# Rebalancing PSUM evacuation between ScalarE and VectorE, and moving weight sums and output staging later in the CIN kernel

A Trainium2 kernel in raw Bass, reviewed for correctness before it was run.

## The reference

~~~python
import numpy as np
import jax
import jax.numpy as jnp
def _softmax(x, axis=-1):
    return jax.nn.softmax(x, axis=axis)
def _gelu(x):
    return jax.nn.gelu(x, approximate=True)
def _silu(x):
    return jax.nn.silu(x)
def _sigmoid(x):
    return jax.nn.sigmoid(x)
def _layernorm(x, axis=-1, eps=1e-05):
    m = jnp.mean(x, axis=axis, keepdims=True)
    v = jnp.var(x, axis=axis, keepdims=True)
    return (x - m) / jnp.sqrt(v + eps)
def _scatter_add(tgt, idx, src, axis=0):
    return tgt.at[idx].add(src)
def _segment_sum(src, seg, n):
    return jax.ops.segment_sum(src, seg, n)
kernel_name = 'mk_rec_standalone_d1_rec_r8_6adf0b'
def setup_inputs(seed: int=0):
    np.random.seed(seed)
    _w = jnp.asarray
    def _rec_inputs():
        import jax
        import jax.numpy as jnp
        _rk = jax.random.key(seed)
        r_x = -0.000611745 + 1.00059 * jax.random.normal(jax.random.fold_in(_rk, 1), (512, 39, 64), jnp.float32)
        return r_x
    r_x = _rec_inputs()
    def _L0_rec_setup():
        import jax, jax.numpy as jnp
        import numpy as np
        B, M, D = (1024, 39, 64)
        H1, H2 = (128, 128)
        def _cin_forward(x, Ws):
            x0 = x
            h = x
            outs = []
            for W in Ws:
                h = jnp.einsum('bid,bjd,ijh->bhd', x0, h, W)
                outs.append(h)
            out = jnp.concatenate(outs, axis=1)
            return out.sum(axis=-1)
        key = jax.random.key(seed)
        kx, k0, k1 = jax.random.split(key, 3)
        x = jax.random.normal(kx, (B, M, D), dtype=jnp.float32)
        W0 = jax.random.uniform(k0, (M, M, H1), minval=-0.05, maxval=0.05, dtype=jnp.float32)
        W1 = jax.random.uniform(k1, (M, H1, H2), minval=-0.05, maxval=0.05, dtype=jnp.float32)
        return {'x': x, 'W0': W0, 'W1': W1}
    _L0_rec_all = _L0_rec_setup()
    _L0_rec_in = {k: v for k, v in _L0_rec_all.items() if k in ('W0', 'W1')}
    del _L0_rec_all
    return {'r_x': r_x, 'L0_rec_W0': _L0_rec_in['W0'], 'L0_rec_W1': _L0_rec_in['W1']}
def reference(r_x, L0_rec_W0, L0_rec_W1):
    import jax
    import jax.numpy as jnp
    def _L0_rec_ref(x, W0, W1):
        import jax, jax.numpy as jnp
        import numpy as np
        B, M, D = (1024, 39, 64)
        H1, H2 = (128, 128)
        def _cin_forward(x, Ws):
            x0 = x
            h = x
            outs = []
            for W in Ws:
                h = jnp.einsum('bid,bjd,ijh->bhd', x0, h, W)
                outs.append(h)
            out = jnp.concatenate(outs, axis=1)
            return out.sum(axis=-1)
        return _cin_forward(x, (W0, W1))
    y = _L0_rec_ref(r_x, L0_rec_W0, L0_rec_W1)
    return y
_drawn_inputs = setup_inputs
def setup_inputs(seed=0):
    import zlib
    import numpy as np
    out = dict(_drawn_inputs(seed))
    spreads = {}
    factors = {}
    for name, (base, spread) in spreads.items():
        noise = np.random.default_rng([zlib.crc32(name.encode()), seed]).standard_normal(out[name].shape)
        drawn = base * np.exp(spread * noise) if base else spread * noise
        out[name] = jnp.asarray(drawn.astype(out[name].dtype))
    for name, factor in factors.items():
        out[name] = (out[name] * factor).astype(out[name].dtype)
    return out
~~~

## The kernel before

This version passed the check below.

~~~python
from contextlib import ExitStack
import concourse.bass as bass
from concourse import mybir
F32 = mybir.dt.float32
ALU = mybir.AluOpType
ONE = 20
PLACES = 40
H0 = list(range(20))
H1 = list(range(21, 40))
N0 = list(range(8))
P0 = list(range(8, 20))
P1 = list(range(21, 32))
N1 = list(range(32, 40))
ROWS = 32
ROW0 = (8, 0)
LIST = 230
SLOTS = 115
EXTRAS = 10
OWN = SLOTS - EXTRAS
X_MAIN = 9
X_N1 = 58
X_N0 = 68
X_WORDS = 78
X_PLACES = list(range(11, 20)) + list(range(40)) + list(range(21, 30)) + N1 + [32, 33] + N0 + [0, 1]
COPIES = 20
FOREIGN = list(range(EXTRAS, EXTRAS + 20))
def lists():
    first = [(i, (i - 9 + k) % 20) for i in range(20) for k in range(10)] + [(10 + i, i) for i in range(10)]
    second = [(21 + i, 21 + (i + k) % 19) for i in range(19) for k in range(10)]
    copies = [(20 + i, ONE) for i in range(COPIES)]
    near = [[[(n + i, n + (i + k) % 8) for i in range(8)] + [(n + i, n + i + 4) for i in range(k, k + 2)]
             for k in (0, 2)] for n in (0, 32)]
    first = near[1][0] + first + near[1][1]
    second = copies[:EXTRAS] + near[0][0] + near[0][1] + second + copies[EXTRAS:]
    assert len(first) == len(second) == LIST
    return first, second
def slot_pairs():
    first, second = lists()
    last = LIST - EXTRAS
    return [first[:SLOTS], second[:SLOTS], first[last:] + first[SLOTS:last], second[last:] + second[SLOTS:last]]
def v_tables():
    names = [("A0", l) for l in H0] + [("AN", l) for l in H0]
    names += [("B0", l) for l in H1] + [("BN", l) for l in H1] + [("BX", l) for l in N0]
    return {name: i for i, name in enumerate(names)}
def terms(which, pair):
    table = v_tables()
    a, b = pair
    both = [(a, b)] if a == b else [(a, b), (b, a)]
    if which and a in N0:
        return [(table["BX", l], m) for l, m in both]
    kept = P1 if which else P0
    return [(table["AB"[which] + ("0" if m in kept else "N"), l], m) for l, m in both]
V_ROWS = len(v_tables())
ONES = [[(0, ONE - 8, 1, EXTRAS, 105), (1, 0, 20, 1, 1)], [(2, ONE - 8, 1, EXTRAS, 105), (1, 0, 20, 2, 1)],
        [(3, ONE, 1, EXTRAS, 105), (1, 0, 20, 3, 1)], [(1, ONE, 1, FOREIGN[-1] + 1, 85), (1, 0, 20, 4, 2)],
        [(1, 0, 20, 6, 4)], [(3, 0, 20, 0, 5)], [(3, 0, 20, 5, 5)]]
NEAR = [[(0, 24, 8, 0, EXTRAS), (2, 24, 8, 0, 2)], [(2, 24, 8, 2, 8), (2, 24, 8, 0, 1)]]
MOVES = sum(len(pieces) for pieces in ONES + NEAR)
def height(pieces):
    return sum(rows * slots for _, _, rows, _, slots in pieces)
def near_rows(pair_of):
    seen, chunks = set(), []
    for pieces in NEAR:
        rows = []
        for quarter, row, count, slot, slots in pieces:
            for c in N1:
                for a, b in pair_of[quarter][slot:slot + slots]:
                    product = tuple(sorted((a, b, c)))
                    rows.append(None if product in seen else product)
                    seen.add(product)
        chunks.append(rows)
    return chunks
IN_BANK = 4
TURNS = -(-OWN // IN_BANK) + 1
NEAR_TURN = 19
NEAR_STRIPS = [(0, 0, 0), (0, 1, 1), (0, 2, 2), (1, 0, 1), (1, 1, 3)]
def first_slot(k):
    return EXTRAS + IN_BANK * (k - (k > NEAR_TURN))
def own_slots(k):
    return [] if k == NEAR_TURN else range(first_slot(k), min(first_slot(k) + IN_BANK, SLOTS))
def mixed_order(pair_of):
    waiting = [[] for _ in range(4)]
    for quarter, steps in enumerate(waiting):
        for k in range(TURNS):
            if k == NEAR_TURN:
                for i, (chunk, _, strip) in enumerate(NEAR_STRIPS):
                    if strip == quarter:
                        steps += [[k, V_ROWS + len(N1) * i + n, chunk, N1[n], 1] for n in range(len(N1))]
                continue
            of = [terms(quarter % 2, pair_of[quarter][j]) for j in own_slots(k)]
            first = len(steps)
            for t in range(2):
                for place, some in enumerate(of):
                    if t >= len(some):
                        continue
                    row, m = some[t]
                    last = steps[-1] if len(steps) > first else None
                    if last and last[1] == row and last[2] + last[4] == place and last[3] + last[4] == m:
                        last[4] += 1
                    else:
                        steps.append([k, row, place, m, 1])
    free, now, order = [0] * 4, 0, []
    while any(waiting):
        behind = min(steps[0][0] for steps in waiting if steps)
        quarter = min((q for q in range(4) if waiting[q] and waiting[q][0][0] <= behind + 1),
                      key=lambda q: (max(free[q], now), -sum(step[4] for step in waiting[q])))
        k, row, place, m, count = waiting[quarter].pop(0)
        order.append((k, quarter, row, place, m, count))
        now = max(free[quarter], now)
        free[quarter] = now + count
    return order
def cin_kernel(nc: bass.Bass, x: bass.AP, u_list: bass.AP, w1: bass.AP, v_first: bass.AP, v_second: bass.AP,
               w0_ones: bass.AP, v_near: bass.AP, out: bass.AP):
    P, ALL_PAIRS, _ = x.shape
    HID = w1.shape[0]
    HALF = P // 2
    PAIRS = 32
    UNIT = 8
    GROUP = 4
    B = 2 * PAIRS
    BATCHES = ALL_PAIRS // PAIRS
    BATCH_UNITS = PAIRS // UNIT
    UNITS = ALL_PAIRS // UNIT
    GROUPS = ALL_PAIRS // GROUP
    BATCH_GROUPS = PAIRS // GROUP
    BANK = 512
    PROD_RING = 4
    X_RING = 6
    PROD = UNIT * 2 * LIST
    XU = UNIT * X_WORDS
    WORDS = 53120
    DIRECT = HID // 8
    PIECES = 16
    PIECE = HID // PIECES
    W1_LOADS = [(0, 1), (1, 2), (2, 4), (4, 8), (8, 16)]
    assert IN_BANK == BANK // HID
    NEAR_WORDS = len(NEAR_STRIPS) * len(N1) * ROWS
    CHUNKS = len(ONES) + len(NEAR)
    ITEMS = SLOTS - EXTRAS + CHUNKS
    ctx = ExitStack()
    with ctx:
        def sem(name):
            return ctx.enter_context(nc.semaphore(name))
        arena = ctx.enter_context(nc.sbuf_tensor("arena", [P, WORDS], F32))
        psum = ctx.enter_context(nc.psum_tensor("psum", [P, 8 * BANK], F32))
        used = [0]
        def take(words):
            at = used[0]
            used[0] += words
            assert used[0] <= WORDS
            return at
        def view(start, *dims, rows=(0, P)):
            return bass.AP(arena, rows[0] * WORDS + start, [[WORDS, rows[1] - rows[0]]] + [[s, n] for s, n in dims])
        def bank_view(start, *dims, rows=(0, P)):
            return bass.AP(psum, rows[0] * 8 * BANK + start,
                           [[8 * BANK, rows[1] - rows[0]]] + [[s, n] for s, n in dims])
        c0 = take(OWN * HID)
        s0 = [take(SLOTS * B) for _ in range(2)]
        take(EXTRAS * B)
        prod0 = take(PROD_RING * PROD)
        x0 = take(X_RING * XU)
        w0_ones0 = take(len(ONES) * HID)
        c_near0 = take(len(NEAR) * HID)
        mask0 = take(1)
        apart0 = take(2 * CHUNKS * B)
        stage0 = take(2 * HID)
        out_sb0 = take(2 * HID)
        v0 = apart0
        v_near0 = v0 + V_ROWS * ROWS
        assert v_near0 + NEAR_WORDS <= WORDS
        v_second0 = s0[0]
        w0_ones_second0 = v_second0 + V_ROWS * ROWS
        v_near_second0 = w0_ones_second0 + len(ONES) * HID
        assert v_near_second0 + NEAR_WORDS <= s0[1]
        w1_0 = s0[1] + EXTRAS * B
        u0 = w1_0 + PLACES * HID
        u_raw0 = u0 + 4 * OWN
        zeros0 = prod0
        assert u_raw0 + 8 * OWN <= prod0
        u_loaded = [sem(f"u_loaded{i}") for i in range(2)]
        zeros_ready = sem("zeros_ready")
        u_ready = sem("u_ready")
        w1_loaded = [sem(f"w1_loaded{i}") for i in range(len(W1_LOADS))]
        v_loaded = sem("v_loaded")
        v_ready = sem("v_ready")
        out1_loaded = sem("out1_loaded")
        out1_ready = sem("out1_ready")
        mask_cleared = sem("mask_cleared")
        mask_ready = sem("mask_ready")
        direct_filled = sem("direct_filled")
        direct_copied = sem("direct_copied")
        direct_moved = sem("direct_moved")
        near_loaded = sem("near_loaded")
        near_ready = sem("near_ready")
        mixed_filled = sem("mixed_filled")
        c_added = sem("c_added")
        x_loaded = [sem(f"x_loaded{i}") for i in range(X_RING)]
        prod_ready = sem("prod_ready")
        filled = sem("filled")
        emptied = sem("emptied")
        apart_moved = [sem(f"apart_moved{i}") for i in range(2)]
        batch_done = sem("batch_done")
        staged = sem("staged")
        out_ready = sem("out_ready")
        out_stored = sem("out_stored")
        PAIR_OF = slot_pairs()
        def mixed_bank(k):
            return k if k < 8 else k % 4
        COUPLES = [4, 6, 0]
        def couple(g):
            return g % 2 if g < BATCH_GROUPS else (g - BATCH_GROUPS) % 3
        def last_user(g):
            earlier = [e for e in range(g) if couple(e) == couple(g)]
            return earlier[-1] if earlier else None
        SUMS_BEHIND = {9: 0, 14: 1, 18: 2, 23: 3}
        PRODUCTS_BEHIND = {8: 2, 13: 3, 18: 4, 23: 5}
        BY_DVE = [2, 5, 8, 11]
        def direct_by_dve(groups):
            return sum(i < groups for i in BY_DVE)
        def direct_by_act(groups):
            return groups - direct_by_dve(groups)
        def direct_part(i, odd, q):
            return (view(c0 + 8 * i + odd, (HID, OWN), (4, 2), (2, 2), rows=(HALF * q, HALF * q + HALF)),
                    bank_view(i % 4 * 2 * BANK + 2 * OWN * q, (2, OWN), (BANK, 2), (1, 2),
                              rows=(HALF * odd, HALF * odd + HALF)))
        def move_apart(engine, n, first_piece, step):
            i = 0
            for chunk, pieces in enumerate(ONES + NEAR):
                at = 0
                for quarter, row, rows, slot, slots in pieces:
                    first = ROWS * quarter + row
                    if quarter >= 2 and slot < EXTRAS:
                        slot += SLOTS
                    if i % step == first_piece:
                        engine.dma_start(view(apart0 + (CHUNKS * (n % 2) + chunk) * B, (1, B), rows=(at, at + rows * slots)),
                                         view(s0[n % 2] + slot * B, (B, slots), (1, B), rows=(first, first + rows)))\
                            .then_inc(apart_moved[n % 2], 16)
                    at += rows * slots
                    i += 1
        block = ctx.enter_context(nc.Block())
        @block.sync
        def _(sp):
            def load_x(u):
                sp.dma_start(view(x0 + u % X_RING * XU, (X_WORDS, UNIT), (1, X_WORDS)),
                             x[:, u * UNIT:(u + 1) * UNIT, :]).then_inc(x_loaded[u % X_RING], 16)
            def load_w1(i):
                words = PLACES * PIECE
                p0, p1 = W1_LOADS[i]
                sp.dma_start(view(w1_0 + p0 * words, (words, p1 - p0), (1, words)), w1[:, p0:p1, :])\
                    .then_inc(w1_loaded[i], 16)
            def load_u(which):
                sp.dma_start(view(u_raw0 + 4 * which * OWN, (1, 4 * OWN)), u_list[which]).then_inc(u_loaded[which], 16)
            load_u(0)
            load_w1(0)
            load_u(1)
            load_w1(1)
            sp.wait_ge(u_loaded[1], 16)
            for i in range(2, len(W1_LOADS)):
                load_w1(i)
            sp.wait_ge(w1_loaded[3], 16)
            sp.dma_start(view(v0, (1, V_ROWS * ROWS)), v_first).then_inc(v_loaded, 16)
            sp.dma_start(view(v_second0, (1, V_ROWS * ROWS)), v_second).then_inc(v_loaded, 16)
            sp.wait_ge(w1_loaded[-1], 16)
            for u in range(BATCH_UNITS):
                load_x(u)
            sp.dma_start(view(w0_ones0, (1, len(ONES) * HID)), w0_ones[0]).then_inc(out1_loaded, 16)
            sp.dma_start(view(w0_ones_second0, (1, len(ONES) * HID)), w0_ones[1]).then_inc(out1_loaded, 16)
            for half, at in enumerate((v_near0, v_near_second0)):
                sp.dma_start(view(at, (1, NEAR_WORDS)), v_near[half]).then_inc(near_loaded, 16)
            for u in range(BATCH_UNITS, X_RING):
                load_x(u)
            def gather(n):
                sp.wait_ge(emptied, BATCH_GROUPS * (n + 1))
                if n == 0:
                    sp.wait_ge(c_added, TURNS)
                if n >= 2:
                    sp.wait_ge(batch_done, n - 1)
                move_apart(sp, n, 0, 2 if n == BATCHES - 1 else 1)
            def store(n):
                sp.wait_ge(out_ready, n + 1)
                sp.dma_start(out[n * B:(n + 1) * B, :], view(out_sb0, (1, 2 * HID), rows=(0, HALF)))\
                    .then_inc(out_stored, 16)
            for u in range(UNITS):
                if u + X_RING < UNITS:
                    sp.wait_ge(filled, 2 * (u + 1))
                    load_x(u + X_RING)
                n, turn = divmod(u, BATCH_UNITS)
                if turn == BATCH_UNITS - 1:
                    gather(n)
                if turn == 2 and n >= 2:
                    store(n - 2)
            for n in range(BATCHES - 2, BATCHES):
                store(n)
            sp.wait_ge(out_stored, 16 * BATCHES)
        @block.vector
        def _(dve):
            add = nc.vector.tensor_tensor
            mult = nc.vector.tensor_tensor
            nc.vector.memset(view(zeros0, (1, 1)), 0.0).then_inc(zeros_ready, 1)
            for which in range(2):
                raw, words = u_raw0 + 4 * which * OWN, 2 * OWN
                dve.wait_ge(u_loaded[which], 16)
                add(view(u0 + which * words, (1, words)), view(raw, (1, words)), view(raw + words, (1, words)), ALU.add)\
                    .then_inc(u_ready, 1)
            def products(u):
                x, to = x0 + u % X_RING * XU, prod0 + u % PROD_RING * PROD
                dve.wait_ge(x_loaded[u % X_RING], 16 * (u // X_RING + 1))
                if u >= PROD_RING:
                    dve.wait_ge(filled, 2 * (u - PROD_RING + 1))
                T, TO = (X_WORDS, UNIT), (2 * LIST, UNIT)
                second = to + LIST
                main, half = x + X_MAIN, x + X_MAIN + 21
                ends = LIST - EXTRAS
                nc.vector.tensor_copy(view(second, TO, (ends, 2), (1, EXTRAS)),
                                      view(main + 20, T, (EXTRAS, 2), (1, EXTRAS)))
                for at, near, ends in ((to, x + X_N1, ends), (second + EXTRAS, x + X_N0, EXTRAS)):
                    mult(view(at, TO, (ends, 2), (1, 8)), view(near, T, (0, 2), (1, 8)), view(near, T, (2, 2), (1, 8)),
                         ALU.mult)
                    mult(view(at + 8, TO, (ends, 2), (1, 2)), view(near, T, (2, 2), (1, 2)),
                         view(near + 4, T, (2, 2), (1, 2)), ALU.mult)
                mult(view(to + EXTRAS, TO, (10, 20), (1, 10)), view(main, T, (1, 20), (0, 10)),
                     view(x, T, (1, 20), (1, 10)), ALU.mult)
                mult(view(to + EXTRAS + 200, TO, (1, 10)), view(main + 10, T, (1, 10)), view(main, T, (1, 10)), ALU.mult)
                mult(view(second + FOREIGN[-1] + 1, TO, (10, 19), (1, 10)), view(half, T, (1, 19), (0, 10)),
                     view(half, T, (1, 19), (1, 10)), ALU.mult).then_inc(prod_ready, 1)
            def take_out(n):
                dve.wait_ge(staged, n + 1)
                if n >= 1:
                    dve.wait_ge(out_stored, 16 * n)
                add(view(out_sb0, (1, 2 * HID), rows=(0, HALF)),
                    bank_view((2 + n % 2) * BANK, (1, 2 * HID), rows=(0, HALF)),
                    view(stage0, (1, 2 * HID), rows=(0, HALF)), ALU.add).then_inc(out_ready, 1)
            for i in BY_DVE:
                dve.wait_ge(direct_filled, i + 1)
                for odd in range(2):
                    for q in range(2):
                        to, source = direct_part(i, odd, q)
                        done = nc.vector.tensor_copy(to, source)
                done.then_inc(direct_moved, 1)
                if i == 8:
                    dve.wait_ge(v_loaded, 32)
                    v = view(v0, (1, V_ROWS * ROWS))
                    add(v, v, view(v_second0, (1, V_ROWS * ROWS)), ALU.add).then_inc(v_ready, 1)
            products(0)
            products(1)
            dve.wait_ge(out1_loaded, 32)
            w = view(w0_ones0, (1, len(ONES) * HID))
            add(w, w, view(w0_ones_second0, (1, len(ONES) * HID)), ALU.add).then_inc(out1_ready, 1)
            dve.wait_ge(near_loaded, 32)
            v = view(v_near0, (1, NEAR_WORDS))
            add(v, v, view(v_near_second0, (1, NEAR_WORDS)), ALU.add).then_inc(near_ready, 1)
            dve.wait_ge(direct_copied, direct_by_act(DIRECT))
            dve.wait_ge(direct_moved, direct_by_dve(DIRECT))
            dve.wait_ge(mask_ready, 1)
            for k in range(TURNS):
                dve.wait_ge(mixed_filled, k + 1)
                bank = mixed_bank(k) * BANK
                if k == NEAR_TURN:
                    for chunk, part, strip in NEAR_STRIPS:
                        done = nc.vector.tensor_copy(
                            view(c_near0 + chunk * HID, (1, HID), rows=(ROWS * part, ROWS * part + ROWS)),
                            bank_view(bank + chunk * HID, (1, HID), rows=(ROWS * strip, ROWS * strip + ROWS)))
                else:
                    words = len(own_slots(k)) * HID
                    c, mixed_terms = view(c0 + (first_slot(k) - EXTRAS) * HID, (1, words)), bank_view(bank, (1, words))
                    if first_slot(k) < FOREIGN[-1]:
                        done = nc.vector.scalar_tensor_tensor(c, c, view(mask0, (1, 1)), mixed_terms, ALU.mult, ALU.add)
                    else:
                        done = add(c, c, mixed_terms, ALU.add)
                done.then_inc(c_added, 1)
                if k in PRODUCTS_BEHIND:
                    products(PRODUCTS_BEHIND[k])
            for u in range(max(PRODUCTS_BEHIND.values()) + 1, UNITS):
                n, turn = divmod(u, BATCH_UNITS)
                if turn == 1 and n >= 3:
                    take_out(n - 3)
                products(u)
            for n in range(BATCHES - 3, BATCHES):
                take_out(n)
        @block.gpsimd
        def _(pool):
            for value, rows in ((1.0, (0, ROWS)), (0.0, (ROWS, HALF)), (1.0, (HALF, P))):
                done = nc.gpsimd.memset(view(mask0, (1, 1), rows=rows), value)
            done.then_inc(mask_cleared, 1)
            weightless = height(NEAR[1][:-1]), height(NEAR[1])
            nc.gpsimd.memset(view(c_near0 + HID, (1, HID), rows=weightless), 0.0).then_inc(mask_cleared, 1)
            pool.wait_ge(mask_cleared, 2)
            nc.gpsimd.memset(view(mask0, (1, 1), rows=(ROWS, ROWS + len(N0))), 1.0).then_inc(mask_ready, 1)
        @block.scalar
        def _(act):
            for i in range(DIRECT):
                if i in BY_DVE:
                    continue
                act.wait_ge(direct_filled, i + 1)
                for odd in range(2):
                    for q in range(2):
                        to, source = direct_part(i, odd, q)
                        done = nc.scalar.copy(to, source)
                done.then_inc(direct_copied, 1)
            def stage(n):
                act.wait_ge(batch_done, n + 1)
                if n >= 1:
                    act.wait_ge(out_ready, n)
                nc.scalar.copy(view(stage0, (1, 2 * HID), rows=(0, HALF)),
                               bank_view((2 + n % 2) * BANK, (1, 2 * HID), rows=(HALF, P))).then_inc(staged, 1)
            act.wait_ge(v_ready, 1)
            act.wait_ge(out1_ready, 1)
            act.wait_ge(near_ready, 1)
            for g in range(GROUPS):
                n, in_batch = divmod(g, BATCH_GROUPS)
                at = COUPLES[couple(g)] * BANK
                if in_batch == 0 and n >= 2:
                    stage(n - 2)
                act.wait_ge(filled, g + 1)
                for odd in range(2):
                    for q in range(2):
                        done = nc.scalar.copy(
                            view(s0[n % 2] + EXTRAS * q * B + 8 * in_batch + 4 * odd, (B, SLOTS), (2, 2), (1, 2),
                                 rows=(HALF * q, HALF * q + HALF)),
                            bank_view(at + 2 * SLOTS * q, (2, SLOTS), (BANK, 2), (1, 2),
                                      rows=(HALF * odd, HALF * odd + HALF)))
                done.then_inc(emptied, 1)
            act.wait_ge(emptied, GROUPS)
            act.wait_ge(batch_done, BATCHES - 2)
            move_apart(act, BATCHES - 1, 1, 2)
            for n in range(BATCHES - 2, BATCHES):
                stage(n)
        @block.tensor
        def _(pe):
            pe.wait_ge(zeros_ready, 1)
            for i in range(4):
                for c in range(4):
                    nc.tensor.matmul(bank_view(7 * BANK, (1, LIST), rows=(ROWS * c, ROWS * c + ROWS)),
                                     view(zeros0, (0, ROWS)), view(zeros0, (0, LIST)), start=True, stop=True)
            for i in range(DIRECT):
                if i >= 4:
                    pe.wait_ge(direct_copied, direct_by_act(i - 3))
                    if direct_by_dve(i - 3):
                        pe.wait_ge(direct_moved, direct_by_dve(i - 3))
                for k in range(8 * i, 8 * i + 8):
                    piece, at = divmod(k, PIECE)
                    for load, (p0, _) in enumerate(W1_LOADS):
                        if at == 0 and piece == p0:
                            pe.wait_ge(w1_loaded[load], 16)
                    two, odd = divmod(k % 8, 2)
                    for which in range(2):
                        c = 2 * odd + which
                        if k == 0:
                            pe.wait_ge(u_ready, which + 1)
                        done = nc.tensor.matmul(
                            bank_view((i % 4 * 2 + two // 2) * BANK + two % 2, (2, 2 * OWN),
                                      rows=(ROWS * c, ROWS * c + ROWS)),
                            view(w1_0 + piece * PLACES * PIECE + ROW0[which] * PIECE + at, (PIECE, ROWS)),
                            view(u0 + which * 2 * OWN, (1, 2 * OWN)), start=True, stop=True)
                done.then_inc(direct_filled, 1)
            def mixed_bank_free(k):
                if k < 8:
                    pe.wait_ge(direct_copied, direct_by_act(DIRECT - 4 + k // 2 + 1))
                    pe.wait_ge(direct_moved, direct_by_dve(DIRECT - 4 + k // 2 + 1))
                else:
                    pe.wait_ge(c_added, k - 8 + 1 if k < 12 else k - 4 + 1)
            def sums(g):
                u, turn = divmod(g, 2)
                before = last_user(g)
                if before is not None:
                    pe.wait_ge(emptied, before + 1)
                else:
                    pe.wait_ge(c_added, COUPLES[couple(g)] + 2 if g < BATCH_GROUPS else TURNS)
                if turn == 0:
                    pe.wait_ge(prod_ready, u + 1)
                for m in range(2):
                    for odd in range(2):
                        pair = GROUP * turn + 2 * odd + m
                        for r in range(2):
                            rows = (HALF * r, HALF * r + HALF)
                            for which in range(2):
                                c = 2 * odd + which
                                done = nc.tensor.matmul(
                                    bank_view((COUPLES[couple(g)] + r) * BANK + m, (2, LIST),
                                              rows=(ROWS * c, ROWS * c + ROWS)),
                                    view(x0 + u % X_RING * XU + pair * X_WORDS + X_MAIN + ROW0[which], (1, ROWS), rows=rows),
                                    view(prod0 + u % PROD_RING * PROD + pair * 2 * LIST + which * LIST, (1, LIST), rows=rows),
                                    start=True, stop=True)
                done.then_inc(filled, 1)
            def weigh(item):
                n, i = divmod(item, ITEMS)
                at = (2 + n % 2) * BANK
                if i == 0:
                    pe.wait_ge(emptied, BATCH_GROUPS * (n + 1))
                    if n == 0:
                        pe.wait_ge(c_added, TURNS)
                    if n >= 2:
                        pe.wait_ge(out_ready, n - 1)
                if i < SLOTS - EXTRAS:
                    j, side = EXTRAS + i, i % 2
                    nc.tensor.matmul(bank_view(at + HID, (1, HID), rows=(HALF * side, HALF * side + HALF)),
                                     view(s0[n % 2] + j * B, (1, B)), view(c0 + (j - EXTRAS) * HID, (1, HID)),
                                     start=i < 2, stop=True, skip_group_check=True)
                    return
                if i == SLOTS - EXTRAS:
                    if n == 0:
                        pe.wait_ge(out1_ready, 1)
                    pe.wait_ge(apart_moved[n % 2], 16 * MOVES * (n // 2 + 1))
                chunk = i - (SLOTS - EXTRAS)
                side, rows = i % 2, (0, height((ONES + NEAR)[chunk]))
                near = chunk >= len(ONES)
                w = c_near0 + (chunk - len(ONES)) * HID if near else w0_ones0 + chunk * HID
                done = nc.tensor.matmul(
                    bank_view(at + HID if near else at, (1, HID), rows=(HALF * side, HALF * side + HALF)),
                    view(apart0 + (CHUNKS * (n % 2) + chunk) * B, (1, B), rows=rows), view(w, (1, HID), rows=rows),
                    start=False, stop=True, skip_group_check=True)
                if i == ITEMS - 1:
                    done.then_inc(batch_done, 1)
            pe.wait_ge(v_ready, 1)
            order = mixed_order(PAIR_OF)
            last_step = {step[0]: i for i, step in enumerate(order)}
            banks_begun, quarters_begun = set(), set()
            for i, (k, c, row, place, m, count) in enumerate(order):
                if k not in banks_begun:
                    mixed_bank_free(k)
                    if k == NEAR_TURN:
                        pe.wait_ge(near_ready, 1)
                        pe.wait_ge(mask_ready, 1)
                    banks_begun.add(k)
                done = nc.tensor.matmul(
                    bank_view(mixed_bank(k) * BANK + place * HID, (1, count * HID), rows=(ROWS * c, ROWS * c + ROWS)),
                    view(v0 + row * ROWS, (1, ROWS)),
                    view(w1_0 + m * PIECE, (PIECE, count), (PLACES * PIECE, PIECES), (1, PIECE)),
                    start=(k, c) not in quarters_begun, stop=True, skip_group_check=True)
                quarters_begun.add((k, c))
                if i == last_step[k]:
                    done.then_inc(mixed_filled, 1)
                    if k in SUMS_BEHIND:
                        sums(2 * SUMS_BEHIND[k])
                        sums(2 * SUMS_BEHIND[k] + 1)
            weighed = 0
            for g in range(BATCH_GROUPS, GROUPS):
                sums(g)
                behind = g - BATCH_GROUPS + 1
                if behind % len(COUPLES) == 0:
                    until = 2 * (ITEMS * behind // BATCH_GROUPS // 2)
                    for item in range(weighed, until):
                        weigh(item)
                    weighed = until
            for item in range(weighed, ITEMS * BATCHES):
                weigh(item)
def kernel(r_x, L0_rec_W0, L0_rec_W1):
    import numpy as _np
    import concourse.bacc as _bacc
    from concourse import mybir as _mybir
    from concourse.bass_utils import run_bass_kernel_spmd as _run
    x, w0, w1 = (_np.asarray(a) for a in (r_x, L0_rec_W0, L0_rec_W1))
    batch, fields, dim = x.shape
    hid = w0.shape[2]
    f32 = _np.float32
    def field(place):
        return place if place < ONE else place - 1
    by_row = x.reshape(batch // 4, 2, 2, fields, dim).transpose(1, 4, 0, 2, 3).reshape(2 * dim, batch // 2, fields)
    places = _np.ones((2 * dim, batch // 2, PLACES), f32)
    for p in H0 + H1:
        places[:, :, p] = by_row[:, :, field(p)]
    w1_places = _np.zeros((hid, PLACES, w1.shape[2]), f32)
    for p in H0 + H1:
        w1_places[:, p] = w1[field(p)]
    pairs = slot_pairs()
    u_list = _np.zeros((2, hid, 2, 2 * OWN), f32)
    for quarter in range(4):
        for j, (a, b) in enumerate(pairs[quarter][EXTRAS:]):
            u_list[quarter % 2, :, 0, quarter // 2 * OWN + j] = w0[field(a), field(b)]
            if a != b:
                u_list[quarter % 2, :, 1, quarter // 2 * OWN + j] = w0[field(b), field(a)]
    w0_ones = _np.zeros((2, 128, len(ONES), hid), f32)
    for i, pieces in enumerate(ONES):
        at = 0
        for quarter, row, rows, slot, slots in pieces:
            for r in range(row, row + rows):
                for a, b in pairs[quarter][slot:slot + slots]:
                    b = r + ROW0[quarter % 2] if b == ONE else b
                    w0_ones[0, at, i] = w0[field(a), field(b)]
                    if a != b:
                        w0_ones[1, at, i] = w0[field(b), field(a)]
                    at += 1
    v = _np.zeros((2, hid, V_ROWS, ROWS), f32)
    for (name, l), row in v_tables().items():
        which = "AB".index(name[0])
        own, far, near, kept = (H1, H0, N0, P1) if which else (H0, H1, N1, P0)
        for r in range(ROWS):
            c = r + ROW0[which]
            if c == ONE:
                continue
            if name[1] == "X":
                full, single = c in near and (c - l) % 2 == 1, False
            elif c in far:
                full, single = True, False
            else:
                full = name[1] == "N" and c in kept and (l not in kept or c > l)
                single = name[1] == "N" and c == l
            if full or single:
                v[0, :, row, r] = w0[field(l), field(c)]
            if full:
                v[1, :, row, r] = w0[field(c), field(l)]
    near = near_rows(pairs)
    v_near = _np.zeros((2, hid, len(NEAR_STRIPS), len(N1), ROWS), f32)
    for i, (chunk, part, _) in enumerate(NEAR_STRIPS):
        for r, product in enumerate(near[chunk][ROWS * part:ROWS * part + ROWS]):
            for m in set(product or ()):
                a, b = (product[t] for t in range(3) if t != product.index(m))
                v_near[0, :, i, m - N1[0], r] = w0[field(a), field(b)]
                if a != b:
                    v_near[1, :, i, m - N1[0], r] = w0[field(b), field(a)]
    w1_pieces = w1_places.reshape(hid, PLACES, 16, -1).transpose(0, 2, 1, 3)
    laid_out = (("x", places[:, :, X_PLACES]), ("u_list", u_list.reshape(2, hid, -1)), ("w1", w1_pieces.reshape(hid, 16, -1)),
                ("v_first", v[0].reshape(hid, -1)), ("v_second", v[1].reshape(hid, -1)),
                ("w0_ones", w0_ones.reshape(2, 128, -1)), ("v_near", v_near.reshape(2, hid, -1)))
    nc = _bacc.Bacc("TRN2", target_bir_lowering=False, num_devices=1)
    arrays, args = {}, []
    for name, a in laid_out:
        a = _np.ascontiguousarray(a)
        arrays[f"in_{name}"] = a
        args.append(nc.dram_tensor(f"in_{name}", a.shape, _mybir.dt.from_np(a.dtype), kind="ExternalInput").ap())
    out_shape = (batch, w0.shape[2] + w1.shape[2])
    args.append(nc.dram_tensor("out", out_shape, _mybir.dt.float32, kind="ExternalOutput").ap())
    cin_kernel(nc, *args)
    r = _run(nc, [arrays], core_ids=[0])
    return r.results[0]["out"]
~~~

## The change

The change evens the load between the two engines that empty PSUM. VectorE takes five of the sixteen direct groups instead of four, and at the end it also takes three of the last sums groups, counted on a new semaphore `last_emptied`. The additions that finish `w0_ones` and `v_near` move behind mixed turn 7, so the mixed sums start sooner. The output staging on ScalarE moves two groups into each batch, and `take_out` one unit later, so that neither engine stalls on weighing that TensorE has not finished.

~~~diff
--- before.py
+++ after.py
@@ -197,8 +197,9 @@
         x_loaded = [sem(f"x_loaded{i}") for i in range(X_RING)]
         prod_ready = sem("prod_ready")
         filled = sem("filled")
         emptied = sem("emptied")
+        last_emptied = sem("last_emptied")
         apart_moved = [sem(f"apart_moved{i}") for i in range(2)]
         batch_done = sem("batch_done")
         staged = sem("staged")
         out_ready = sem("out_ready")
@@ -213,17 +214,30 @@
             earlier = [e for e in range(g) if couple(e) == couple(g)]
             return earlier[-1] if earlier else None
         SUMS_BEHIND = {9: 0, 14: 1, 18: 2, 23: 3}
         PRODUCTS_BEHIND = {8: 2, 13: 3, 18: 4, 23: 5}
-        BY_DVE = [2, 5, 8, 11]
+        BY_DVE = [1, 4, 6, 9, 13]
         def direct_by_dve(groups):
             return sum(i < groups for i in BY_DVE)
         def direct_by_act(groups):
             return groups - direct_by_dve(groups)
         def direct_part(i, odd, q):
             return (view(c0 + 8 * i + odd, (HID, OWN), (4, 2), (2, 2), rows=(HALF * q, HALF * q + HALF)),
                     bank_view(i % 4 * 2 * BANK + 2 * OWN * q, (2, OWN), (BANK, 2), (1, 2),
                               rows=(HALF * odd, HALF * odd + HALF)))
+        LAST_BY_DVE = [GROUPS - 5, GROUPS - 3, GROUPS - 1]
+        STAGE_BEHIND = 2
+        def sums_part(g, odd, q):
+            n, in_batch = divmod(g, BATCH_GROUPS)
+            return (view(s0[n % 2] + EXTRAS * q * B + 8 * in_batch + 4 * odd, (B, SLOTS), (2, 2), (1, 2),
+                         rows=(HALF * q, HALF * q + HALF)),
+                    bank_view(COUPLES[couple(g)] * BANK + 2 * SLOTS * q, (2, SLOTS), (BANK, 2), (1, 2),
+                              rows=(HALF * odd, HALF * odd + HALF)))
+        def wait_emptied(engine, groups):
+            by_dve = sum(g < groups for g in LAST_BY_DVE)
+            engine.wait_ge(emptied, groups - by_dve)
+            if by_dve:
+                engine.wait_ge(last_emptied, by_dve)
         def move_apart(engine, n, first_piece, step):
             i = 0
             for chunk, pieces in enumerate(ONES + NEAR):
                 at = 0
@@ -269,9 +283,9 @@
                 sp.dma_start(view(at, (1, NEAR_WORDS)), v_near[half]).then_inc(near_loaded, 16)
             for u in range(BATCH_UNITS, X_RING):
                 load_x(u)
             def gather(n):
-                sp.wait_ge(emptied, BATCH_GROUPS * (n + 1))
+                wait_emptied(sp, BATCH_GROUPS * (n + 1))
                 if n == 0:
                     sp.wait_ge(c_added, TURNS)
                 if n >= 2:
                     sp.wait_ge(batch_done, n - 1)
@@ -336,20 +350,14 @@
                     for q in range(2):
                         to, source = direct_part(i, odd, q)
                         done = nc.vector.tensor_copy(to, source)
                 done.then_inc(direct_moved, 1)
-                if i == 8:
+                if i == 9:
                     dve.wait_ge(v_loaded, 32)
                     v = view(v0, (1, V_ROWS * ROWS))
                     add(v, v, view(v_second0, (1, V_ROWS * ROWS)), ALU.add).then_inc(v_ready, 1)
             products(0)
             products(1)
-            dve.wait_ge(out1_loaded, 32)
-            w = view(w0_ones0, (1, len(ONES) * HID))
-            add(w, w, view(w0_ones_second0, (1, len(ONES) * HID)), ALU.add).then_inc(out1_ready, 1)
-            dve.wait_ge(near_loaded, 32)
-            v = view(v_near0, (1, NEAR_WORDS))
-            add(v, v, view(v_near_second0, (1, NEAR_WORDS)), ALU.add).then_inc(near_ready, 1)
             dve.wait_ge(direct_copied, direct_by_act(DIRECT))
             dve.wait_ge(direct_moved, direct_by_dve(DIRECT))
             dve.wait_ge(mask_ready, 1)
             for k in range(TURNS):
@@ -367,16 +375,32 @@
                         done = nc.vector.scalar_tensor_tensor(c, c, view(mask0, (1, 1)), mixed_terms, ALU.mult, ALU.add)
                     else:
                         done = add(c, c, mixed_terms, ALU.add)
                 done.then_inc(c_added, 1)
+                if k == 7:
+                    dve.wait_ge(out1_loaded, 32)
+                    w = view(w0_ones0, (1, len(ONES) * HID))
+                    add(w, w, view(w0_ones_second0, (1, len(ONES) * HID)), ALU.add).then_inc(out1_ready, 1)
+                    dve.wait_ge(near_loaded, 32)
+                    v = view(v_near0, (1, NEAR_WORDS))
+                    add(v, v, view(v_near_second0, (1, NEAR_WORDS)), ALU.add).then_inc(near_ready, 1)
                 if k in PRODUCTS_BEHIND:
                     products(PRODUCTS_BEHIND[k])
             for u in range(max(PRODUCTS_BEHIND.values()) + 1, UNITS):
                 n, turn = divmod(u, BATCH_UNITS)
-                if turn == 1 and n >= 3:
+                if turn == 2 and n >= 3:
                     take_out(n - 3)
                 products(u)
-            for n in range(BATCHES - 3, BATCHES):
+            for g in LAST_BY_DVE:
+                dve.wait_ge(filled, g + 1)
+                for odd in range(2):
+                    for q in range(2):
+                        to, source = sums_part(g, odd, q)
+                        done = nc.vector.tensor_copy(to, source)
+                done.then_inc(last_emptied, 1)
+                if g == LAST_BY_DVE[0]:
+                    take_out(BATCHES - 3)
+            for n in range(BATCHES - 2, BATCHES):
                 take_out(n)
         @block.gpsimd
         def _(pool):
             for value, rows in ((1.0, (0, ROWS)), (0.0, (ROWS, HALF)), (1.0, (HALF, P))):
@@ -407,21 +431,19 @@
             act.wait_ge(out1_ready, 1)
             act.wait_ge(near_ready, 1)
             for g in range(GROUPS):
                 n, in_batch = divmod(g, BATCH_GROUPS)
-                at = COUPLES[couple(g)] * BANK
-                if in_batch == 0 and n >= 2:
+                if in_batch == STAGE_BEHIND and n >= 2:
                     stage(n - 2)
+                if g in LAST_BY_DVE:
+                    continue
                 act.wait_ge(filled, g + 1)
                 for odd in range(2):
                     for q in range(2):
-                        done = nc.scalar.copy(
-                            view(s0[n % 2] + EXTRAS * q * B + 8 * in_batch + 4 * odd, (B, SLOTS), (2, 2), (1, 2),
-                                 rows=(HALF * q, HALF * q + HALF)),
-                            bank_view(at + 2 * SLOTS * q, (2, SLOTS), (BANK, 2), (1, 2),
-                                      rows=(HALF * odd, HALF * odd + HALF)))
+                        to, source = sums_part(g, odd, q)
+                        done = nc.scalar.copy(to, source)
                 done.then_inc(emptied, 1)
-            act.wait_ge(emptied, GROUPS)
+            wait_emptied(act, GROUPS)
             act.wait_ge(batch_done, BATCHES - 2)
             move_apart(act, BATCHES - 1, 1, 2)
             for n in range(BATCHES - 2, BATCHES):
                 stage(n)
@@ -462,9 +484,9 @@
             def sums(g):
                 u, turn = divmod(g, 2)
                 before = last_user(g)
                 if before is not None:
-                    pe.wait_ge(emptied, before + 1)
+                    wait_emptied(pe, before + 1)
                 else:
                     pe.wait_ge(c_added, COUPLES[couple(g)] + 2 if g < BATCH_GROUPS else TURNS)
                 if turn == 0:
                     pe.wait_ge(prod_ready, u + 1)
@@ -485,9 +507,9 @@
             def weigh(item):
                 n, i = divmod(item, ITEMS)
                 at = (2 + n % 2) * BANK
                 if i == 0:
-                    pe.wait_ge(emptied, BATCH_GROUPS * (n + 1))
+                    wait_emptied(pe, BATCH_GROUPS * (n + 1))
                     if n == 0:
                         pe.wait_ge(c_added, TURNS)
                     if n >= 2:
                         pe.wait_ge(out_ready, n - 1)
~~~

## The check

The check is the build for the chip, then a run in the instruction-level simulator with its race detector on. The run must end, and the outputs must be finite and agree with the reference within bounds. The ways it can end:

A. it passes
B. a data race: two accesses to the same memory (SBUF, PSUM or DRAM) that nothing orders, a PSUM bank conflict among them
C. a semaphore race: a wait that different increments can meet, or an increment or clear that is not ordered with a wait and can change what the wait sees
D. deadlock or hang: instructions wait on each other for ever, whether the build finds the cycle, the simulator stops, or the run times out
E. NaN or inf turns up in an output or on the way
F. wrong values: finite, but they differ from the reference by more than the check allows
G. a read of memory that was never written or still holds another tile's data, or an access out of bounds
H. the build refuses the kernel: no space, an operand or instruction that the hardware rules do not allow, or a check of the builder such as low-precision accumulation
I. the chip stops the program with an error

## The review, before the run

Sizes: `BATCHES` 8, `GROUPS` 64, `BATCH_GROUPS` 8, `ITEMS` 105 + 9 = 114, `LAST_BY_DVE` = [59, 61, 63].

**Direct phase, safe.** `BY_DVE = [1, 4, 6, 9, 13]` leaves 11 groups to ScalarE, and every wait goes through `direct_by_act` and `direct_by_dve`. Group 5 on TensorE waits for one of each. The mixed banks wait for groups 12 to 15 the same way. `v_ready` moves to i == 9, which is in the list.

**Weight sums at k == 7, safe.** `out1_ready` and `near_ready` still precede every ScalarE write to `s0[0]`. TensorE needs `near_ready` only at turn 19. The first sums come behind turn 9, so there is no cycle.

**Last groups, safe.**
- `emptied` ends at 61 and `last_emptied` at 3, one producer each.
- `sums(62)` waits for 59 and 1; `sums(63)` waits for 60 and 1.
- - Group 59 uses banks 4/5, 60 uses 6/7, 61 uses 0/1, 62 uses 4/5 and 63 uses 6/7, so VectorE and ScalarE are on different banks in neighbouring groups, and the waits of `sums(62)` and `sums(63)` order the groups that share banks.
- By group 59, `batch_done` for batch 5 (after g = 55) is already behind `stage(5)` at g = 58.

**Deadlock, none found.** `take_out(n - 3)` at turn 2 precedes `products(4n + 2)`. The matching weigh wait falls at g = 8n to 8n + 2, which needs only `products(4n + 1)`. SP blocks in `store(n - 3)` only after `load_x(4n + 4)` is issued. `take_out(5)` finds `staged` at 6 and `out_stored` at 80.

**`stage0`, `out_sb0`, banks 2/3, safe.** `out_ready`, `staged` and `out_stored` still chain their uses.

**`s0[n % 2]`, least trust.** ScalarE writes batch n's sums over those of batch n − 2. The earlier readers are the weigh matmuls of batch n − 2 and the DMAs of `gather(n - 2)`.

In the old code `stage(n - 2)` ran at `in_batch == 0`. Its `act.wait_ge(batch_done, n + 1)`, with n − 2 as argument, held back the first overwrite as well as the staging. The new test is `if in_batch == STAGE_BEHIND and n >= 2`, so groups 8n and 8n + 1 are copied before that wait. What remains is `act.wait_ge(filled, g + 1)`.

`filled` covers the weighing only if TensorE finishes batch n − 2 before `sums(8n)`. Inside the loop over the groups, weighing is issued only when `behind % 3 == 0`. Batch n − 2 therefore ends at the first multiple of 3 at or above 8(n − 1), and g = behind + 7.

| n | behind | batch n − 2 ends after |
|---|---|---|
| 2 | 9 | `sums(16)` = 8n |
| 3 | 18 | `sums(25)` = 8n + 1 |
| 4 | 24 | `sums(31)` = 8n − 1 |

n = 4 and 7 are covered by program order; n = 2, 3, 5 and 6 are not.

At n = 2, `until` is 84 at behind = 6 and 128 at behind = 9. After `sums(16)` raises `filled` to 17, TensorE still has batch 0 items 84 to 113. Items 84 to 104 read slots 94 to 114 through `view(s0[n % 2] + j * B, (1, B))`, all 64 columns and 128 rows.

ScalarE, released by the same 17, writes columns 0 to 7 of every slot of `s0[0]`. The engines order themselves only by semaphores (the Trainium skill, "Trainium Architecture — The Big Picture"), and none stands here. TensorE's next wait on `emptied`, for batch 1, asks for 16, which does not include group 16's copy.

The `gather(0)` DMAs are exposed too. TensorE learns of their end through `apart_moved` at item 105, after `sums(16)`, so ScalarE has no completion edge from them before the write.

Values would suffer as well: four short copies can overwrite slots that 21 matmuls have yet to read. With the detector on, the unordered write and read should be reported before any output is compared. A `batch_done` wait at `in_batch == 0`, with only the staging copy delayed, would close it.

**Shapes, dtypes, allocation.** `sums_part` reproduces the old views. All data is fp32, `tensor_copy` from PSUM to SBUF is legal, and the arena is unchanged.

Chances: A 4, B 86, C 2, D 2, E 0, F 4, G 1, H 1, I 0.
Forecast: B.

## The result

The version failed with a data race.

~~~text
RaceCondition: Single-core race (core 0)
WRITE(arena) without proper synchronization with prior op READ(arena) that updates apart_moved0 to 16, but this WRITE only waited on apart_moved0 >= 0. The prior op is SDMA packets on HWDGE queue of SP (qSPDynamicHW) engines 0,1,2,3,4,5,6,7,8,9,10,11,12,13,14 (#23 on engine 0).
Prior Instruction I-84 :  SP DMACopy wait:S[c_added]>=28 out=[dt.float32@arena_set+48417:[[53120, 105], [1, 1], [1, 64]]] in=[dt.float32@arena_set+651520:[[53120, 1], [64, 105], [1, 64]]] queue=qSPDynamicHW mode=Copy oob_is_err=True cce_op=AluOpType.bypass single_packet=False ant_dge_precooked=False  update:S[apart_moved0]+=16
Current Instruction I-876 : ACT TensorCopy wait:S[filled]>=17 out=[dt.float32@arena_set+13440:[[53120, 64], [64, 115], [1, 4]]] in=[dt.float32@psum_set:[[4096, 64], [2, 115], [512, 2], [1, 2]]] 
~~~

## The repair

A later version passed the same check. Against the failing version:

~~~diff
--- before.py
+++ after.py
@@ -225,7 +225,6 @@
                     bank_view(i % 4 * 2 * BANK + 2 * OWN * q, (2, OWN), (BANK, 2), (1, 2),
                               rows=(HALF * odd, HALF * odd + HALF)))
         LAST_BY_DVE = [GROUPS - 5, GROUPS - 3, GROUPS - 1]
-        STAGE_BEHIND = 2
         def sums_part(g, odd, q):
             n, in_batch = divmod(g, BATCH_GROUPS)
             return (view(s0[n % 2] + EXTRAS * q * B + 8 * in_batch + 4 * odd, (B, SLOTS), (2, 2), (1, 2),
@@ -387,7 +386,7 @@
                     products(PRODUCTS_BEHIND[k])
             for u in range(max(PRODUCTS_BEHIND.values()) + 1, UNITS):
                 n, turn = divmod(u, BATCH_UNITS)
-                if turn == 2 and n >= 3:
+                if turn == 1 and n >= 3:
                     take_out(n - 3)
                 products(u)
             for g in LAST_BY_DVE:
@@ -432,7 +431,7 @@
             act.wait_ge(near_ready, 1)
             for g in range(GROUPS):
                 n, in_batch = divmod(g, BATCH_GROUPS)
-                if in_batch == STAGE_BEHIND and n >= 2:
+                if in_batch == 0 and n >= 2:
                     stage(n - 2)
                 if g in LAST_BY_DVE:
                     continue
@@ -555,12 +554,13 @@
                     if k in SUMS_BEHIND:
                         sums(2 * SUMS_BEHIND[k])
                         sums(2 * SUMS_BEHIND[k] + 1)
+            LEAD = {15: 10, 18: 10, 21: 6}
             weighed = 0
             for g in range(BATCH_GROUPS, GROUPS):
                 sums(g)
                 behind = g - BATCH_GROUPS + 1
                 if behind % len(COUPLES) == 0:
-                    until = 2 * (ITEMS * behind // BATCH_GROUPS // 2)
+                    until = 2 * ((ITEMS * behind // BATCH_GROUPS + LEAD.get(behind % (3 * BATCH_GROUPS), 0)) // 2)
                     for item in range(weighed, until):
                         weigh(item)
                     weighed = until
~~~

## Which parts matter

Each of these was run through the same check:

- only the part of the repair at lines 390 to 390 (from `if turn == 2 and n >= 3:`) of the failing version: failed with a data race, as before
- only the part of the repair at lines 435 to 435 (from `if in_batch == STAGE_BEHIND and n >= 2:`) of the failing version: passed the check
- only the part of the repair at lines 558 to 558 (from `weighed = 0`) of the failing version: failed with a data race, as before

## Why

**The fault.** `s0[0]` and `s0[1]` each serve every second batch, so ScalarE's copies for batch n overwrite the sums of batch n − 2. Two sets of readers must be done first: the DMAs of `gather(n - 2)` and the weigh matmuls of batch n − 2. The one edge from both that ScalarE had in every batch was `act.wait_ge(batch_done, n + 1)` inside `stage`, which with argument n − 2 asks for n − 1. `batch_done` rises on the last weigh item of a batch, and TensorE issues that item after `pe.wait_ge(apart_moved[n % 2], 16 * MOVES * (n // 2 + 1))`. One wait therefore guarded the staging copy and also the reuse of `s0`.

The change tests `if in_batch == STAGE_BEHIND and n >= 2`, with `STAGE_BEHIND = 2`. Groups 8n and 8n + 1 are then copied before that wait, behind `act.wait_ge(filled, g + 1)` alone.

**How the message arises.** The current instruction waits for `filled` 17, so g = 16, n = 2, in_batch = 0. It writes at 13440, which is `s0[0]` (105 × 128): partitions 0 to 63, 115 slots, columns 0 to 3. The `couple(16)` bank is 0, as printed.

The prior read starts at 651520 = 12 × 53120 + 14080, and 14080 = 13440 + 10 × 64. That is partition 12, slots 10 to 114: the first piece of `ONES`, `(0, ONE - 8, 1, EXTRAS, 105)`. Its wait on `c_added` 28 (`TURNS`) and its increment to 16 make it the first DMA of `gather(0)`. The two overlap on partition 12, slots 10 to 114, columns 0 to 3.

`filled` 17 cannot carry that DMA's end. With 114 items a batch, `until` is 84 after `sums(13)` and 128 after `sums(16)`. TensorE first waits for `apart_moved[0]` (16 × 15 = 240) at item 105, after `sums(16)` has raised `filled`. This is the tool's "only waited on apart_moved0 >= 0".

By the same count, items 84 to 104 of batch 0 are unordered with the same copies. Batches n = 3, 5 and 6 have the same gap; n = 4 and 7 are covered by TensorE's program order. No run shows these other pairs, since the message names one.

**The repair.** The line that matters is `if in_batch == 0 and n >= 2:`. It puts `stage(n - 2)`, and with it the `batch_done` wait, before the first copy into `s0[n % 2]`. Alone, it passed the check. It is a cure: `batch_done` rises on the batch's last weigh item, which TensorE issues after the matmuls that read `s0` and after its wait for the full DMA count.

Moving `take_out` back to turn 1 did not help alone, and the single-line run passed with `take_out` still at turn 2. The run of the part at line 558 also failed, but that part only defines `LEAD`; the `until` line that uses it, 563, lies outside it, so the run does not test the earlier weighing. By the code, `LEAD` leaves `behind` = 9 untouched, so batch 0 would still end after `sums(16)`; it only shifts how early some weighing is issued. Deleting the `STAGE_BEHIND` constant is tidying.

The new evacuation split (`LAST_BY_DVE`, `last_emptied`, `BY_DVE`) and the later weight sums stay in the passing version and have no part in the fault.

**Not settled.** The message shows a missing order, not whether the DMA was still reading when the copy ran, and no output values are shown. A bare `batch_done` wait at in_batch 0 with the staging copy left at group 2 would give the same order; it was not run.

## On a chip

It could do harm: the hardware gives ScalarE no order against the DMA or TensorE, so new sums could land in `s0[0]` before items 84 to 104 read it, and batch 0 would be weighed in part with values of batch 2. The reported DMA can be issued once groups 0 to 7 are emptied and `c_added` is 28, some groups earlier, and may well have finished by then, so the matmuls look the likelier victims. This rests on the code and on the Trainium skill, "Trainium Architecture — The Big Picture", which says engines run in parallel and synchronise only through semaphores; no chip run is shown.

## The review in hindsight

The review was right in letter, buffer and cause. The deciding step was to ask what the moved `stage(n - 2)` call had ordered besides its own copy: its `batch_done` wait "held back the first overwrite as well as the staging".

The second step was not to accept `filled` as a substitute. The review counted `until` at 84 and 128 and so placed the end of batch 0 after `sums(16)`, with the same exposure at n = 3, 5 and 6.

Its main example was the 21 weigh matmuls, while the tool named a DMA of `gather(0)`. The review listed that pair too, with the right reason: TensorE learns of the DMAs' end "at item 105, after `sums(16)`". Its proposed repair keeps the staging copy late and moves only the wait; that was not run, but it puts the wait where the passing version has it.

## What to carry to other kernels

When a call that contains a wait is moved later, list everything the old position held back, including later writes on the same engine to buffers the call never touches. For a double-buffered store, find for each reader of batch n − 2, DMAs included, the semaphore edge that reaches the first write of batch n. A neighbouring semaphore such as `filled` is a substitute only if every old reader is behind the producer before its increment, the producer's own readers by program order and the others, DMAs included, by a wait it has already made; count that for every batch, since here it held for some batches and not for others.
